# A change to a kernel

A Trainium2 kernel in raw Bass. Each change is traced through the code before it is run; then its result is given, and at the end why.

## The inputs

From the reference program:

~~~python
kernel_name = 'mk_hybrid_d1_jaxref_r8_2a3c00'
~~~

The reference program's inputs, by name, type and shape:

~~~text
L0_attn_a_x: float32 [8, 512, 128]
L0_attn_a_w_qkv: float32 [384, 128]
L0_attn_a_w_proj: float32 [128, 128]
L0_attn_a_b_proj: float32 [128]
L0_attn_b_W_in: float32 [772, 128]
L0_attn_b_conv_w: float32 [512, 4]
L0_attn_b_conv_b: float32 [512]
L0_attn_b_dt_bias: float32 [4]
L0_attn_b_A_log: float32 [4]
L0_attn_b_D: float32 [4]
L0_attn_b_norm_w: float32 [256]
L0_attn_b_W_out: float32 [128, 256]
L0_ffn_scale: float32 [128]
L0_ffn_gate_w: float32 [16, 128]
L0_ffn_gate_b: float32 [16]
L0_ffn_mlp1_w: float32 [16, 256, 128]
L0_ffn_mlp1_b: float32 [16, 256]
L0_ffn_mlp2_w: float32 [16, 128, 128]
L0_ffn_mlp2_b: float32 [16, 128]
~~~

## The kernel

This version passes the check below. Parts that the changes do not touch are left out, as marked.

~~~python
from contextlib import ExitStack
import numpy as np
import concourse.bass as bass
from concourse import mybir
F32 = mybir.dt.float32
F32R = mybir.dt.float32r
BF16 = mybir.dt.bfloat16
ALU = mybir.AluOpType
ACT = mybir.ActivationFunctionType
AX = mybir.AxisListType
P = 128
NB = 8
SEQ = 512
NT = SEQ // P
D = 128
NE = 16
TOPK = 4
I = 128
HEAD = 8
LN_EPS = 1e-5
ALPHA = 1.702
LIMIT = 7.0
CONV_W = 4
PAD = CONV_W
NH = 4
HD = 64
DI = NH * HD
NJ = 4
# ... lines 29 to 32 left out
PE_TILES = (0, 1)
DVE_TILES = (2, 3)
def build(nc, x, w_qkv, w_proj, b_proj, W_in, conv_w, conv_b, dt_bias, A_log, Dskip, norm_w, W_out,
          ffn_scale, gate_w, gate_b, mlp1_w, mlp1_b, mlp2_w, mlp2_b, out):
    with ExitStack() as ctx:
# ... lines 38 to 47 left out
        ident = sb("ident", [P, P])
        ones = sb("ones", [P, P])
        upto = sb("upto", [P, P])
        after = sb("after", [P, P])
# ... lines 52 to 58 left out
        b1_rows = sb("b1_rows", [NE, 2 * I])
# ... lines 60 to 64 left out
        vecs = sb("vecs", [P, 160])
        w1_hi = sb("w1_hi", [P, NE, I], F32R)
        w1_lo = sb("w1_lo", [P, NE, I], F32R)
        w2_hi = sb("w2_hi", [P, NE, D], F32R)
        w2_lo = sb("w2_lo", [P, NE, D], F32R)
        b1T = sb("b1T", [P, NE])
# ... lines 71 to 87 left out
        in_rows = sb("in_rows", [P, 6, D])
        dt_rows = sb("dt_rows", [NH, D])
        out_rows = sb("out_rows", [P, DI])
        conv_taps = sb("conv_taps", [P, NJ, CONV_W])
        col_rows = sb("col_rows", [NJ + 2, P])
        cols = sb("cols", [P, NJ + 2])
        conv_bias, norm_col = cols[:, 0:NJ], cols[:, NJ:]
        tapT = sb("tapT", [P, 2, len(PE_TILES), CONV_W, P], F32R)
        bcT = sb("bcT", [P, 2, len(DVE_TILES), P], F32R)
        zT = sb("zT", [P, 2, DI], F32R)
        dtT = sb("dtT", [P, 2, NH], F32R)
        outT = sb("outT", [P, 2, D])
        skip_diag = sb("skip_diag", [P, 2, P])
        neg_A = sb("neg_A", [P, NH])
        with ExitStack() as stage:
# ... lines 103 to 115 left out
            w2_rows = own("w2_rows", [P, NE, I])
            w1_rows = own("w1_rows", [P, NE, D])
            tap_rows = w1_rows.rearrange("p (k w) d -> p k w d", w=CONV_W)
# ... lines 119 to 151 left out
        ps = ctx.enter_context(nc.psum_tensor("ps", [P, 8, 512], F32))
        def bank(i):
            return ps[:, i, :]
# ... lines 155 to 158 left out
        w_ffn = sem("w_ffn")
# ... lines 160 to 162 left out
        consts_late = sem("consts_late")
# ... lines 164 to 166 left out
        prep2_ps = sem("prep2_ps")
        prep2_sb = sem("prep2_sb")
        prep2_hi = sem("prep2_hi")
# ... lines 170 to 173 left out
        N_LATE = 2
        VB, VG, VDT, VA, VD = 0, D, D + NE, D + NE + NH, D + NE + 2 * NH
        VEND = VD + NH
        b_proj_all = vecs[:, VB:VB + D]
        gate_b_all = vecs[:, VG:VG + NE]
        S1 = {n: sem("attn_" + n) for n in (
            "stats", "aggr", "rstd", "xn", "xnT_ps", "xnT", "q_ps", "q", "v_ps", "v", "scores", "max", "probs",
            "pT_ps", "pT", "o_ps", "rec", "o", "y_ps", "xb", "x1")}
# ... lines 182 to 192 left out
        R1, R2 = router_sems("router1_"), router_sems("router2_")
# ... lines 194 to 199 left out
            "g", "sq", "rms", "gn", "gT_ps", "gT", "o_ps", "x")}
        w_ssm = sem("w_ssm")
        taps_ready = sem("taps_ready")
        prep3_ps = sem("prep3_ps")
        prep3_sb = sem("prep3_sb")
# ... lines 205 to 211 stand in the diff
            if isinstance(value, int) and value <= 0:
                return
            eng.wait_ge(s, value)
        def skew_pairs(eng, step, before={}):
            for i in range(-1, 3):
                if i in before:
                    before[i]()
                step(i, i % 2, True, i >= 0, i >= 1, i >= 2)
            with eng.Fori(3, NB - 2, 2) as i:
                step(i, 1, True, True, True, True)
                step(i + 1, 0, True, True, True, True)
            step(NB - 1, (NB - 1) % 2, False, True, True, True)
        LAG = 3
        def done(F):
            return NB if F is F2 else 0
        def least(a, cap):
            return min(a, cap) if isinstance(a, int) else a
        @block.sync
        def _(eng):
# ... lines 231 to 235 left out
            eng.dma_start(w1_rows[:, :, :], mlp1_w.rearrange("e (i two) d -> i two e d", two=2)[:, 0]).then_inc(w_ffn, 16)
            eng.dma_start(w2_rows[:, :, :], mlp2_w.rearrange("e h i -> h e i")).then_inc(w_ffn, 16)
            eng.dma_start(b1_rows[:, :], mlp1_b).then_inc(w_ffn, 16)
# ... lines 239 to 241 left out
            eng.dma_start(in_rows[:, :, :], W_in[0:6 * P].rearrange("(m p) d -> p m d", p=P)).then_inc(w_ssm, 16)
            eng.dma_start(dt_rows[:, :], W_in[6 * P:]).then_inc(w_ssm, 16)
            eng.dma_start(out_rows[:, :], W_out).then_inc(w_ssm, 16)
            eng.dma_start(conv_taps[:, :, :], conv_w.rearrange("(j p) w -> p j w", p=P)).then_inc(w_ssm, 16)
            eng.dma_start(col_rows[0:NJ, :], conv_b.rearrange("(j p) -> j p", p=P)).then_inc(w_ssm, 16)
            eng.dma_start(col_rows[NJ:NJ + 2, :], norm_w.rearrange("(j p) -> j p", p=P)).then_inc(w_ssm, 16)
# ... lines 248 to 297 left out
        def _(eng):
            c = [0, 0]
            def const(ins, late=0):
                ins.then_inc((consts, consts_late)[late], 1)
# ... lines 302 to 310 left out
            def late_constants():
                const(eng.affine_select(out=upto[:, :], in_=ones[:, :], compare_op=ALU.is_ge, fill=0.0, base=0,
                                        pattern=[[1, P]], channel_multiplier=-1), 1)
                const(eng.affine_select(out=after[:, :], in_=ones[:, :], compare_op=ALU.is_gt, fill=0.0, base=0,
                                        pattern=[[-1, P]], channel_multiplier=1), 1)
                assert c[1] == N_LATE
            def ssm_weights():
                eng.wait_ge(w_ssm, 96)
                eng.wait_ge(prep_sb, 3)
                eng.wait_ge(prep2_ps, NE // 4)
                for k, j in enumerate(PE_TILES):
                    eng.tensor_tensor(tap_rows[:, k, :, :], in_rows[:, 2 + j, :].unsqueeze(1).to_broadcast([P, CONV_W, D]),
                                      conv_taps[:, j, :].unsqueeze(2).to_broadcast([P, CONV_W, D]),
                                      ALU.mult).then_inc(taps_ready, 1)
                for j in range(2):
                    eng.tensor_tensor(skip_diag[:, j, :].rearrange("c (h p) -> c h p", h=2),
                                      ident[:, :].rearrange("c (h p) -> c h p", h=2),
                                      vecs[:, VD + 2 * j:VD + 2 * j + 2].unsqueeze(2).to_broadcast([P, 2, HD]),
                                      ALU.mult).then_inc(taps_ready, 1)
            def router_chain(R, b):
# ... lines 331 to 340 left out
                tt(rt_small[:, 2, :], rt_small[:, 1, :], rt_small[:, 1, :], ALU.mult)
                tt(rt_small[:, 3, :], rt_small[:, 2, :], var, ALU.mult)
                tt(rt_small[:, 4, :], rt_small[:, 3, :], eps4[:, :], ALU.add)
                tt(rt_small[:, 5, :], rt_small[:, 4, :], mhalf4[:, :], ALU.pow)
                tt(rt_small[:, 6, :], rt_small[:, 5, :], rt_small[:, 1, :], ALU.mult)
                tt(rt_small[:, 7, :], rt_small[:, 1, :], ones[:, 0:NT], ALU.add)
                eng.tensor_tensor(rt_small[:, 8, :], rt_small[:, 1, :], rt_mv[:, :, 0], ALU.mult).then_inc(R["pool"], 1)
            def router_stash(R, b):
                eng.wait_ge(R["t"], b + 1).then_inc(passed, 1)
                eng.wait_ge(R["t_hi"], b + 1).then_inc(passed, 1)
                eng.tensor_tensor(ffn_lo[:, b, :], tT[:, :], ffn_hi[:, b, :].bitcast(F32),
                                  ALU.subtract).then_inc(R["stash"], 1)
# ... lines 353 to 358 left out
            def add_bias(b):
                eng.wait_ge(S1["xn"], NT * b + NT).then_inc(passed, 1)
                if isinstance(b, int) and b == 0:
# ... lines 362 to 365 left out
            def step(i, odd, first, second, third, fourth):
                if first:
                    ln1_chain(i + 1)
                    add_bias(i + 1)
                if fourth:
# ... lines 371 to 377 stand in the diff
                wait(eng, rows_hi, b + done(F) + 1)
                eng.tensor_tensor(rows_r[PSTEP:PSTEP + NE, b, :], rows_f[PSTEP:PSTEP + NE, :],
                                  rows_r[PSTEP:PSTEP + NE, b, :].bitcast(F32), ALU.subtract).then_inc(rows_lo, 1)
                wait(eng, rows_lo, b + done(F) + 1)
            def router_end(R):
# ... lines 383 to 388 left out
            lo = slice(2 * PSTEP, KR)
            eng.tensor_tensor(b2_st[lo, :], b2_rows[lo, :], b2_st[lo, :].bitcast(F32), ALU.subtract).then_inc(b2_split, 1)
            eng.wait_ge(b2_split, 2)
            rows_split(F1, 0)
            router_end(R1)
# ... lines 394 to 401 left out
            def ramps(b, par, c):
# ... lines 403 to 405 left out
                eng.tensor_tensor(ramp[:, c % 2, :, :], upto[:, :].unsqueeze(1).to_broadcast([P, NH, P]),
                                  dt_a[:, par, 1, c, :].unsqueeze(2).to_broadcast([P, NH, P]),
                                  ALU.mult).then_inc(M["ramp"], 1)
            def weigh(b, par, c):
# ... lines 410 to 414 left out
                eng.tensor_tensor(xw[:, c % 2, :].rearrange("s (h p) -> s h p", h=NH),
                                  xb_tok[:, c % 2, 0:2, :].rearrange("s j (h p) -> s (j h) p", p=HD),
                                  to_end[:, c % 2, :].unsqueeze(2).to_broadcast([P, NH, HD]),
                                  ALU.mult).then_inc(M["xw"], 1)
            def fade(b, par, c):
                wait(eng, M["state"], (NT - 1) * b + c)
                eng.tensor_tensor(state_d[:, :].rearrange("n (h p) -> n h p", h=NH),
                                  state[:, (c - 1) % 2, :].rearrange("n (h p) -> n h p", h=NH),
                                  decay[:, par, 1, c, :].unsqueeze(2).to_broadcast([P, NH, HD]),
                                  ALU.mult).then_inc(M["state_d"], 1)
            def gate(b, par, c):
# ... lines 426 to 429 left out
                eng.tensor_tensor(g[:, c % 2, :], y[:, c % 2, :], zs[:, par, c, :], ALU.mult).then_inc(M["g"], 1)
# ... lines 431 to 437 left out
            eng.wait_ge(prep3_sb, PREP3)
            def step(i, odd, first, second, third, fourth):
# ... lines 440 to 477 left out
        def _(eng):
# ... lines 479 to 482 left out
            eng.activation(a_qk[:, :], bank(0)[:, 0:D], ACT.Copy, scale=float(HEAD) ** -0.5).then_inc(prep_sb, 1)
            eng.wait_ge(prep_ps, 2)
            eng.activation(vpg[:, :], bank(1)[:, 0:2 * D + NE], ACT.Copy).then_inc(prep_sb, 1)
            eng.wait_ge(prep_ps, 3)
            eng.activation(vecs[:, 0:VEND], bank(2)[:, 0:VEND], ACT.Copy).then_inc(prep_sb, 1)
            def exps(b, r):
# ... lines 489 to 491 left out
                eng.activation(probs[:, r, :], bank(r), ACT.Exp, bias=neg_max[:, r:r + 1],
                               accum_out=row_sum[:, r:r + 1]).then_inc(S1["probs"], 1)
            def pT(b, r):
                wait(eng, S1["pT_ps"], NT * b + r + 1)
                wait(eng, S1["o_ps"], NT * (b - 1) + r + 1)
                eng.activation(probsT[:, r, :, :], bank(r).rearrange("k (t q) -> k t q", t=NT),
                               ACT.Copy).then_inc(S1["pT"], 1)
            def xnT_out(b, par):
# ... lines 500 to 502 left out
                eng.activation(xnT[:, par, :], bank(4), ACT.Copy).then_inc(S1["xnT"], 1)
            def q_out(b, par):
                wait(eng, S1["q_ps"], b + 1)
                wait(eng, S1["scores"], NT * (b - 1))
                eng.activation(qT[:, par, :], bank(4), ACT.Copy).then_inc(S1["q"], 1)
            def v_out(b, par):
                wait(eng, S1["v_ps"], b + 1)
                wait(eng, S1["o_ps"], NT * (b - 1))
                eng.activation(v[:, par, :, :], bank(6).rearrange("k (t h) -> k t h", t=NT), ACT.Copy).then_inc(S1["v"], 1)
            def attn_out(b, r):
# ... lines 513 to 515 left out
                eng.activation(attn[:, r, :], bank(5)[:, r * D:(r + 1) * D], ACT.Copy,
                               scale=row_rec[:, r:r + 1]).then_inc(S1["o"], 1)
            def router_t(R, b, at):
# ... lines 519 to 521 left out
                eng.activation(tT[:, :], bank(at), ACT.Copy, scale=scale_col[:, 0:1]).then_inc(R["t"], 1)
                eng.wait_ge(R["t"], b + 1).then_inc(passed, 1)
                eng.activation(ffn_hi[:, b, :], tT[:, :], ACT.Copy).then_inc(R["t_hi"], 1)
            def router_exp(R, b):
                wait(eng, R["shift"], b + 1)
                wait(eng, R["em"], b)
                eng.activation(rt_tmp[:, 1, :, :], rt_tmp[:, 0, :, :], ACT.Exp).then_inc(R["exp"], 1)
# ... lines 529 to 593 stand in the diff
                elif q == 4:
                    router_t(R, NB - 1, 7)
                elif q == 6:
                    router_exp(R, NB - 1)
                elif q == 7:
                    router_out(R, NB - 1, bank(7))
            router_t(R1, NB - 2, 7)
            router_exp(R1, NB - 2)
            eng.wait_ge(cleared, 5)
            eng.activation(top_col[:, :], limit_col[:, :], ACT.Silu, scale=ALPHA).then_inc(prep2_sb, 1)
            def split(F, b, q):
                wait(eng, F["s"], NQ * (b + done(F)) + q + 1)
                wait(eng, F["out"], NQ * (b + done(F)) + q + 1 - NR)
                eng.activation(s_hi[:, q % NR, :, :], s_ring[:, q % NR, :, :], ACT.Copy).then_inc(F["hi"], 1)
            def ffn(F, b, peeled, tail=False, after_pair=None):
                for q in range(NQ):
                    if q == LAG and (tail or not peeled):
                        wait(eng, F["out"], NQ * (b + done(F)))
                        wait(eng, F["back"], b + done(F) - 1)
                        eng.activation(acc_sb[:, :], bank(6), ACT.Copy).then_inc(F["acc_sb"], 1)
                    if not tail:
                        for e in (2 * q, 2 * q + 1):
                            wait(eng, F["h"], NE * (b + done(F)) + e + 1)
                            wait(eng, F["lo"], NQ * (b + done(F)) + q + 1 - NR)
                            eng.activation(s_ring[:, q % NR, e % 2, :], bank(e % 4), ACT.Silu, bias=b1T[:, e:e + 1],
                                           scale=ALPHA).then_inc(F["act"], 1)
# ... lines 620 to 625 left out
            eng.wait_ge(prep2_sb, 9)
            eng.wait_ge(prep3_sb, PREP3)
            ffn(F1, 0, True, after_pair=lambda q: router_rest(R1, q))
# ... lines 629 to 632 left out
            eng.wait_ge(prep3_sb, PREP3)
            def u_out(b):
                wait(eng, M["uT_ps"], b + 1)
                wait(eng, M["cv_ps"], NJ * b)
                wait(eng, M["dt_ps"], b)
                wait(eng, M["z_ps"], 2 * b)
                eng.activation(uT[:, 0, PAD:], bank(7), ACT.Copy).then_inc(M["uT"], 1)
            def conv_first(b, k):
                j = DVE_TILES[k]
                wait(eng, M["cv_ps"], NJ * b + k + 1)
                wait(eng, M["xs"], 3 * b)
                eng.activation(conv_acc[:, j, :], bank(7 - k), ACT.Identity, bias=conv_bias[:, j:j + 1],
                               scale=conv_taps[:, j, CONV_W - 1:CONV_W]).then_inc(M["tap"], 1)
            def conv_out(b):
                j = PE_TILES[0]
                wait(eng, M["cv_ps"], NJ * b + 3)
# ... lines 649 to 657 left out
            def xs_last(b, par):
                j = PE_TILES[1]
                wait(eng, M["cv_ps"], NJ * b + 4)
                wait(eng, M["y_ps"], NT * (b - 1))
                eng.activation(xs[:, par, j, :], bank(6), ACT.Silu, bias=conv_bias[:, j:j + 1]).then_inc(M["xs"], 1)
            def z_out(b, par, k):
                wait(eng, M["z_ps"], 2 * b + k + 1)
                wait(eng, M["g"], NT * (b - 1))
                eng.activation(zs[:, par, 2 * k:2 * k + 2, :], bank(6 + k).rearrange("t (c e) -> t c e", c=2),
                               ACT.Copy).then_inc(M["z_raw"], 1)
# ... lines 668 to 672 left out
            def dt_exp(b):
                wait(eng, M["dt_m"], b + 1)
                wait(eng, M["a"], b)
                eng.activation(dt_tmp[:, 2, :], dt_tmp[:, 1, :], ACT.Exp).then_inc(M["dt_u"], 1)
# ... lines 677 to 713 left out
            def step(i, odd, first, second, third, fourth):
# ... lines 715 to 777 left out
        def _(eng):
# ... lines 779 to 786 left out
            def xn_out(b):
                wait(eng, S1["rstd"], 2 * b + 2)
                wait(eng, S1["xnT_ps"], b)
                for r in range(NT):
                    eng.tensor_scalar(xn[:, r, :], X[:, b, r, :], ln1_mv[:, r, 0:1], ln1_rs[:, r:r + 1],
                                      ALU.subtract, ALU.mult).then_inc(S1["xn"], 1)
# ... lines 793 to 805 left out
            def router_stats(R, b, before):
                eng.wait_ge(before, b + 1).then_inc(passed, 1)
# ... lines 808 to 812 left out
            def router_norm(R, b):
                wait(eng, R["pool"], 9 * b + 9)
                wait(eng, R["t_ps"], b)
                for r in range(NT):
                    eng.tensor_scalar(t0[:, r, :], X[:, b, r, :], rt_mv[:, r, 0:1], rt_small[:, 6, r:r + 1],
                                      ALU.subtract, ALU.mult).then_inc(R["t0"], 1)
                eng.wait_ge(R["t0"], NT * b + NT).then_inc(passed, 1)
                for r in range(NT):
                    eng.tensor_scalar(X[:, b, r, :], X[:, b, r, :], rt_small[:, 7, r:r + 1], rt_small[:, 8, r:r + 1],
                                      ALU.mult, ALU.subtract).then_inc(R["xn"], 1)
# ... lines 823 to 828 left out
            def router_top(R, b):
# ... lines 830 to 836 left out
                eng.tensor_tensor(sh, logits[:, :, 0:NE], top8[:, :, 0:1].to_broadcast([P, NT, NE]),
                                  ALU.subtract).then_inc(R["shift"], 1)
# ... lines 839 to 843 left out
            def router_weights(R, b):
# ... lines 845 to 847 left out
                eng.tensor_tensor(em, ex, mk, ALU.mult).then_inc(R["em"], 1)
# ... lines 849 to 855 left out
                link(eng.reciprocal(rt_sum[:, 1, :], rt_sum[:, 0, :]))
                wait(eng, R["rt_ps"], b)
                eng.tensor_tensor(rt_w[:, :, 0:NE], em, rt_sum[:, 1, :].unsqueeze(2).to_broadcast([P, NT, NE]),
                                  ALU.mult).then_inc(R["w"], 1)
            for buffer, value in ((limit_col[:, :], LIMIT), (logits[:, :, NE:], LOWEST), (rt_w[:, :, :], 0.0),
# ... lines 861 to 866 stand in the diff
                if second:
                    maxes(i, 0)
                if first:
# ... lines 870 to 914 stand in the diff
                elif q == 3:
                    router_norm(R, NB - 1)
                elif q == 5:
                    router_lg(R, NB - 1, bank(7)[:, 0:NT * NE])
                    router_top(R, NB - 1)
                elif q == 6:
                    router_weights(R, NB - 1)
            x1_out(NB - 1)
            router_stats(R1, NB - 1, S1["x1"])
            router_lg(R1, NB - 2, bank(7)[:, 0:NT * NE])
            router_top(R1, NB - 2)
            def split(F, b, q):
                wait(eng, F["hi"], NQ * (b + done(F)) + q + 1)
                wait(eng, F["out"], NQ * (b + done(F)) + q + 1 - NR)
                eng.tensor_tensor(s_lo[:, q % NR, :, :], s_ring[:, q % NR, :, :], s_hi[:, q % NR, :, :].bitcast(F32),
                                  ALU.subtract).then_inc(F["lo"], 1)
            def ssm_stats(b, early=False):
                if isinstance(b, int) and b == 0 and not early:
# ... lines 933 to 939 left out
            def ssm_xn(b, early=False):
                if isinstance(b, int) and b == 0 and not early:
# ... lines 942 to 944 left out
                for r in range(NT):
                    eng.tensor_scalar(xn[:, r, :], X[:, b, r, :], ln1_mv[:, r, 0:1], ln1_rs[:, r:r + 1],
                                      ALU.subtract, ALU.mult).then_inc(M["xn"], 1)
# ... lines 948 to 951 left out
            def ffn(F, b, peeled, tail=False, after_pair=None):
                for q in range(NQ):
                    if q == LAG + 2 and not tail and not peeled:
                        add_sum(F, b - 1, 7)
                    if not tail:
                        wait(eng, F["act"], NE * (b + done(F)) + 2 * q + 2)
                        wait(eng, r_in[q % NR], 16 * (2 * (b + done(F)) + q // NR + 1))
                        eng.scalar_tensor_tensor(out=s_ring[:, q % NR, :, :], in0=s_ring[:, q % NR, :, :],
                                                 scalar=top_col[:, 0:1], in1=r_all[:, q % NR, :, :], op0=ALU.min,
                                                 op1=ALU.mult).then_inc(F["s"], 1)
# ... lines 962 to 967 left out
            eng.wait_ge(prep2_sb, 9)
# ... lines 969 to 975 left out
            eng.wait_ge(prep3_sb, PREP3)
            eng.tensor_scalar(neg_A[:, :], neg_A[:, :], -1.0, None, ALU.mult).then_inc(taps_ready, 1)
            def u_low(b):
                if isinstance(b, int) and b == 0:
                    eng.wait_ge(F1["lo"], NQ * NB)
                    eng.wait_ge(F1["out"], NQ * NB)
                    eng.memset(uT[:, :, 0:PAD].bitcast(F32), 0.0).then_inc(taps_ready, 1)
                wait(eng, M["uT"], b + 1)
                wait(eng, M["cv_ps"], NJ * b)
                wait(eng, M["dt_ps"], b)
                wait(eng, M["z_ps"], 2 * b)
                eng.tensor_tensor(uT[:, 1, PAD:], bank(7), uT[:, 0, PAD:].bitcast(F32),
                                  ALU.subtract).then_inc(M["u_lo"], 1)
            def conv_tap(b, k, s):
# ... lines 990 to 994 left out
                eng.scalar_tensor_tensor(out=conv_acc[:, j, s:], in0=bank(7 - k)[:, 0:SEQ - s],
                                         scalar=conv_taps[:, j, CONV_W - 1 - s:CONV_W - s], in1=conv_acc[:, j, s:],
                                         op0=ALU.mult, op1=ALU.add).then_inc(M["conv"], 1)
            def dt_arg(b):
                wait(eng, M["dt_ps"], b + 1)
                eng.tensor_tensor(dt_tmp[:, 0, :].rearrange("p (c h) -> p c h", h=NH),
                                  bank(4)[:, 0:NT * NH].rearrange("p (c h) -> p c h", h=NH),
                                  vecs[:, VDT:VDT + NH].unsqueeze(1).to_broadcast([P, NT, NH]), ALU.add).then_inc(M["dt_x"], 1)
# ... lines 1003 to 1080 left out
            def step(i, odd, first, second, third, fourth):
# ... lines 1082 to 1145 left out
            skew_pairs(eng, step, before={0: lambda: add_sum(F1, NB - 1, 0)})
# ... lines 1147 to 1159 left out
        def _(eng):
# ... lines 1161 to 1163 left out
            eng.transpose(bank(1)[:, 0:D], qkv_rows[:, 2, :], ident[:, :])
            eng.transpose(bank(1)[:, D:2 * D], proj_rows[:, :], ident[:, :])
            eng.transpose(bank(1)[:, 2 * D:2 * D + NE], gate_rows[:, :], ident[0:NE, 0:NE]).then_inc(prep_ps, 1)
            eng.wait_ge(w_vecs, 6 * 16)
            eng.matmul(bank(2)[:, 0:VEND], ones[0:1, :], vec_row[0:1, 0:VEND], start=True, stop=True).then_inc(prep_ps, 1)
            eng.wait_ge(prep_sb, 3)
# ... lines 1170 to 1180 stand in the diff
                wait(eng, S1["xn"], NT * b + NT)
                wait(eng, S1["q"], b)
                for r in range(NT):
                    mm = eng.transpose(bank(4)[:, r:SEQ:NT], xn[:, r, :], ident[:, :])
                mm.then_inc(S1["xnT_ps"], 1)
# ... lines 1186 to 1195 left out
            def p_turn(b, r):
                wait(eng, S1["probs"], NT * b + r + 1)
                for t in range(NT):
                    mm = eng.transpose(bank(r)[:, t * P:(t + 1) * P], probs[:, r, t * P:(t + 1) * P], ident[:, :])
                mm.then_inc(S1["pT_ps"], 1)
            def pv(b, par, r):
                wait(eng, S1["v"], b + 1)
                wait(eng, S1["o"], NT * b)
                wait(eng, S1["pT"], NT * b + r + 1)
# ... lines 1205 to 1208 left out
            def project(b):
                wait(eng, S1["o"], NT * b + NT)
                wait(eng, S1["v"], least(b + 2, NB))
                for r in range(NT):
                    mm = eng.matmul(bank(6)[:, r * D:(r + 1) * D], attn[:, r, :], wpT, start=True, stop=True)
# ... lines 1214 to 1219 stand in the diff
                mm.then_inc(R["t_ps"], 1)
            def router_logits(R, b, lg_bank, bank_free):
                wait(eng, R["t"], b + 1)
                bank_free()
                for r in range(NT):
                    mm = eng.matmul(lg_bank[:, r * NE:(r + 1) * NE], tT[:, r * P:(r + 1) * P], gateT, start=True, stop=True)
                mm.then_inc(R["lg_ps"], 1)
            def router_parts(R, b, rt_bank, bank_free):
# ... lines 1228 to 1237 stand in the diff
                    scores(i, odd, 2)
                if third:
# ... lines 1240 to 1296 stand in the diff
                elif q == 4:
                    router_turn(R, NB - 1, 7, lambda: wait(eng, R["route"], NB - 1))
                elif q == 5:
                    router_logits(R, NB - 1, bank(7), lambda: None)
                elif q == 7:
                    router_parts(R, NB - 1, bank(7), lambda: wait(eng, R["lg"], NB))
            project(NB - 1)
            router_turn(R1, NB - 2, 7, lambda: wait(eng, R1["route"], NB - 2))
            router_logits(R1, NB - 2, bank(7), lambda: None)
            def ffn_out(F, b, q):
                wait(eng, F["lo"], NQ * (b + done(F)) + q + 1)
                if q == 0:
                    wait(eng, F["acc_sb"], b + done(F))
                    if isinstance(b, int) and b == 0:
# ... lines 1311 to 1313 left out
                for k in range(2):
                    e, hi, lo = 2 * q + k, s_hi[:, q % NR, k, :], s_lo[:, q % NR, k, :]
                    eng.matmul(bank(6), w2_hi[:, e, :], hi, start=False, stop=False)
                    eng.matmul(bank(6), w2_hi[:, e, :], lo, start=False, stop=False)
                    mm = eng.matmul(bank(6), w2_lo[:, e, :], hi, start=False, stop=(e == NE - 1))
                mm.then_inc(F["out"], 1)
            def turn_sum(F, b, at):
                wait(eng, F["acc_sb"], b + done(F) + 1)
                wait(eng, F["x"], b + done(F))
                for r in range(NT):
                    mm = eng.transpose(bank(at)[:, r * P:(r + 1) * P], acc_sb[:, r * P:(r + 1) * P], ident[:, :])
                mm.then_inc(F["back"], 1)
            def ffn(F, b, peeled, tail=False, after_pair=None):
                for q in range(NQ):
                    if not tail:
                        for e in (2 * q, 2 * q + 1):
                            wait(eng, F["act"], NE * (b + done(F)) + e + 1 - 4)
                            if F is F2 and e == 3 and isinstance(b, int) and b == 0:
# ... lines 1332 to 1334 left out
                            eng.matmul(bank(e % 4), w1_lo[:, e, :], ffn_hi[:, b, :], start=False, stop=True).then_inc(F["h"], 1)
# ... lines 1336 to 1344 left out
            eng.wait_ge(prep2_sb, NE // 2)
            eng.wait_ge(b2_split, 2)
            eng.wait_ge(R1["stash"], 1)
            eng.wait_ge(R1["route"], 1)
            ffn(F1, 0, True, after_pair=lambda q: router_rest(R1, q))
            eng.wait_ge(R1["stash"], NB)
            eng.wait_ge(R1["route"], NB)
# ... lines 1352 to 1370 left out
            def project_in(b, k):
# ... lines 1372 to 1375 left out
                product(bank(7 - k), parts_of(bcT, k, slice(None)), parts_of(uT, slice(PAD, None))).then_inc(M["cv_ps"], 1)
            def conv(b, k, half):
                if half == 0:
                    if isinstance(b, int) and b == 0:
                        eng.wait_ge(taps_ready, PH + 4)
# ... lines 1381 to 1496 left out
            def step(i, odd, first, second, third, fourth):
# ... lines 1498 to 1603 left out
~~~

## The check

Each version is built for the chip and then run in the instruction-level simulator with its race detector on. The run must end, and the outputs must be finite and agree with the reference within bounds. A version can fail by a data race, a semaphore race, a deadlock, NaN or inf, wrong values, a read of memory that it has not written, or a refusal by the build. The simulator fills memory that was never written with NaN and refuses most reads of bytes that still belong to an earlier tile.

## Change 1, to the kernel above

~~~diff
--- before.py
+++ after.py
@@ -205,7 +205,8 @@
         prep3_hi = sem("prep3_hi")
         route_dram = [nc.dram_tensor(f"route{k}_dram", (NB, NE, SEQ), F32).ap() for k in (1, 2)]
         block = ctx.enter_context(nc.Block())
-        PREP3 = 6
+        PREP3 = 5
+        PREP_STEPS, PREP_EACH = 2, 6
         B1 = NH + NJ + 2
         PH = len(PE_TILES)
         def wait(eng, s, value):
@@ -371,7 +372,7 @@
                     router_stash(R1, i - 2)
                 if third:
                     router_chain(R1, i - 1)
-            skew_pairs(eng, step, before={1: late_constants, 2: ssm_weights})
+            skew_pairs(eng, step, before={1: lambda: (late_constants(), ssm_weights())})
             def rows_split(F, b):
                 wait(eng, rows_in, 48 * (b + done(F) + 1))
                 eng.tensor_copy(rows_r[:, b, :], rows_f[:, :]).then_inc(rows_hi, 1)
@@ -529,65 +530,78 @@
             def router_out(R, b, rt_bank):
                 eng.wait_ge(R["rt_ps"], b + 1).then_inc(passed, 1)
                 eng.activation(route_cols[:, b, :], rt_bank[:, 0:P], ACT.Copy).then_inc(R["route"], 1)
+            def prep(b, k):
+                if not (isinstance(b, int) and 0 <= b < PREP_STEPS):
+                    return
+                n = PREP_EACH * b + k
+                quad = n % 4
+                experts = slice(4 * quad, 4 * quad + 4)
+                if n < NE // 2:
+                    eng.wait_ge(prep2_ps, n + 1)
+                if n < NE // 4:
+                    eng.activation(w1_hi[:, experts, :], bank(7).rearrange("d (e i) -> d e i", e=4),
+                                   ACT.Copy).then_inc(prep2_hi, 1)
+                elif n < NE // 2:
+                    eng.activation(w2_hi[:, experts, :], bank(7).rearrange("i (e h) -> i e h", e=4),
+                                   ACT.Copy, scale=(LIMIT + 1.0) / ALPHA).then_inc(prep2_hi, 1)
+                elif n < NE // 2 + PH:
+                    j = n - NE // 2
+                    eng.wait_ge(prep3_ps, j + 1)
+                    eng.activation(tapT[:, 0, j, :, :], bank(7).rearrange("d (w c) -> d w c", w=CONV_W),
+                                   ACT.Copy).then_inc(prep3_hi, 1)
+                elif n == NE // 2 + PH:
+                    eng.wait_ge(prep3_ps, PH + 1)
+                    eng.activation(bcT[:, 0, :, :], bank(7)[:, 0:2 * P].rearrange("d (j c) -> d j c", j=2),
+                                   ACT.Copy).then_inc(prep3_hi, 1)
+                    eng.activation(zT[:, 0, :], bank(7)[:, 2 * P:4 * P], ACT.Copy).then_inc(prep3_hi, 1)
+                else:
+                    eng.wait_ge(prep3_ps, PH + 2)
+                    eng.activation(dtT[:, 0, :], bank(7)[:, 0:NH], ACT.Copy).then_inc(prep3_hi, 1)
+                    eng.activation(b1T[:, :], bank(7)[:, B1:B1 + NE], ACT.Copy, scale=ALPHA).then_inc(prep3_hi, 1)
+                    eng.activation(cols[:, :], bank(7)[:, NH:NH + NJ + 2], ACT.Copy).then_inc(prep3_hi, 1)
+                    eng.wait_ge(prep3_hi, PH + 5)
+                    for j in range(2):
+                        eng.activation(outT[:, j, :], bank(7)[:, P * (j + 1):P * (j + 2)], ACT.Copy,
+                                       scale=norm_col[:, j:j + 1]).then_inc(prep3_hi, 1)
+                    eng.activation(neg_A[:, :], vecs[:, VA:VA + NH], ACT.Exp).then_inc(prep3_hi, 1)
             def step(i, odd, first, second, third, fourth):
                 if fourth:
                     router_t(R1, i - 2, 7)
                 if second:
                     exps(i, 0)
                     exps(i, 1)
+                    prep(i, 0)
+                    prep(i, 1)
                 if first:
                     xnT_out(i + 1, 1 - odd)
                 if second:
                     pT(i, 0)
+                    prep(i, 2)
                 if first:
                     q_out(i + 1, 1 - odd)
                 if second:
                     exps(i, 2)
                     exps(i, 3)
+                    prep(i, 3)
                     pT(i, 1)
                 if fourth:
                     router_exp(R1, i - 2)
                 if second:
                     pT(i, 2)
+                    prep(i, 4)
                     pT(i, 3)
                     attn_out(i, 0)
                 if fourth:
                     router_out(R1, i - 2, bank(7))
                 if second:
                     attn_out(i, 1)
+                    prep(i, 5)
                     attn_out(i, 2)
                 if first:
                     v_out(i + 1, 1 - odd)
                 if second:
                     attn_out(i, 3)
-            def expert_weights_1():
-                for quad in range(NE // 4):
-                    eng.wait_ge(prep2_ps, quad + 1)
-                    eng.activation(w1_hi[:, 4 * quad:4 * quad + 4, :], bank(quad).rearrange("d (e i) -> d e i", e=4),
-                                   ACT.Copy).then_inc(prep2_hi, 1)
-            def expert_weights_2():
-                for quad in range(NE // 4):
-                    eng.wait_ge(prep2_ps, 4 + quad + 1)
-                    eng.activation(w2_hi[:, 4 * quad:4 * quad + 4, :], bank(quad).rearrange("i (e h) -> i e h", e=4),
-                                   ACT.Copy, scale=(LIMIT + 1.0) / ALPHA).then_inc(prep2_hi, 1)
-                for k in range(PH):
-                    eng.wait_ge(prep3_ps, k + 1)
-                    eng.activation(tapT[:, 0, k, :, :], bank(k).rearrange("d (w c) -> d w c", w=CONV_W),
-                                   ACT.Copy).then_inc(prep3_hi, 1)
-                eng.wait_ge(prep3_ps, PH + 1)
-                eng.activation(bcT[:, 0, :, :], bank(2)[:, 0:2 * P].rearrange("d (j c) -> d j c", j=2),
-                               ACT.Copy).then_inc(prep3_hi, 1)
-                eng.activation(zT[:, 0, :], bank(2)[:, 2 * P:4 * P], ACT.Copy).then_inc(prep3_hi, 1)
-                eng.wait_ge(prep3_ps, PH + 2)
-                eng.activation(dtT[:, 0, :], bank(3)[:, 0:NH], ACT.Copy).then_inc(prep3_hi, 1)
-                eng.activation(b1T[:, :], bank(3)[:, B1:B1 + NE], ACT.Copy, scale=ALPHA).then_inc(prep3_hi, 1)
-                eng.activation(cols[:, :], bank(3)[:, NH:NH + NJ + 2], ACT.Copy).then_inc(prep3_hi, 1)
-                eng.wait_ge(prep3_hi, PH + 5)
-                for j in range(2):
-                    eng.activation(outT[:, j, :], bank(3)[:, P * (j + 1):P * (j + 2)], ACT.Copy,
-                                   scale=norm_col[:, j:j + 1]).then_inc(prep3_hi, 1)
-                eng.activation(neg_A[:, :], vecs[:, VA:VA + NH], ACT.Exp).then_inc(prep3_sb, 1)
-            skew_pairs(eng, step, before={1: expert_weights_1, 2: expert_weights_2})
+            skew_pairs(eng, step)
             def router_rest(R, q):
                 if q == 2:
                     router_out(R, NB - 2, bank(7))
@@ -861,6 +875,36 @@
                                   (b2_rows[:, :], 0.0), (rows_f[:, :], 0.0)):
                 eng.memset(buffer, value).then_inc(cleared, 1)
             eng.wait_ge(x_first, 16)
+            def prep(b, k):
+                if not (isinstance(b, int) and 0 <= b < PREP_STEPS):
+                    return
+                n = PREP_EACH * b + k
+                quad = n % 4
+                experts = slice(4 * quad, 4 * quad + 4)
+                if n < NE // 2:
+                    eng.wait_ge(prep2_hi, n + 1)
+                if n < NE // 4:
+                    eng.tensor_tensor(w1_lo[:, experts, :], bank(7).rearrange("d (e i) -> d e i", e=4),
+                                      w1_hi[:, experts, :].bitcast(F32), ALU.subtract).then_inc(prep2_sb, 1)
+                elif n < NE // 2:
+                    eng.scalar_tensor_tensor(out=w2_lo[:, experts, :], in0=bank(7).rearrange("i (e h) -> i e h", e=4),
+                                             scalar=(LIMIT + 1.0) / ALPHA, in1=w2_hi[:, experts, :].bitcast(F32),
+                                             op0=ALU.mult, op1=ALU.subtract).then_inc(prep2_sb, 1)
+                elif n < NE // 2 + PH:
+                    j = n - NE // 2
+                    eng.wait_ge(prep3_hi, j + 1)
+                    eng.tensor_tensor(tapT[:, 1, j, :, :], bank(7).rearrange("d (w c) -> d w c", w=CONV_W),
+                                      tapT[:, 0, j, :, :].bitcast(F32), ALU.subtract).then_inc(prep3_sb, 1)
+                elif n == NE // 2 + PH:
+                    eng.wait_ge(prep3_hi, PH + 2)
+                    eng.tensor_tensor(bcT[:, 1, :, :], bank(7)[:, 0:2 * P].rearrange("d (j c) -> d j c", j=2),
+                                      bcT[:, 0, :, :].bitcast(F32), ALU.subtract).then_inc(prep3_sb, 1)
+                    eng.tensor_tensor(zT[:, 1, :], bank(7)[:, 2 * P:4 * P], zT[:, 0, :].bitcast(F32),
+                                      ALU.subtract).then_inc(prep3_sb, 1)
+                else:
+                    eng.wait_ge(prep3_hi, PH + 8)
+                    eng.tensor_tensor(dtT[:, 1, :], bank(7)[:, 0:NH], dtT[:, 0, :].bitcast(F32),
+                                      ALU.subtract).then_inc(prep3_sb, 1)
             def step(i, odd, first, second, third, fourth):
                 if first:
                     ln1_stats(i + 1)
@@ -870,45 +914,27 @@
                     xn_out(i + 1)
                 if second:
                     maxes(i, 1)
+                    prep(i, 0)
                     maxes(i, 2)
                 if third:
                     x1_out(i - 1)
                     router_stats(R1, i - 1, S1["x1"])
                 if second:
                     maxes(i, 3)
+                    prep(i, 1)
+                    prep(i, 2)
                 if fourth:
                     router_lg(R1, i - 2, bank(7)[:, 0:NT * NE])
                     router_top(R1, i - 2)
                     router_weights(R1, i - 2)
                 if second:
                     recip(i)
+                    prep(i, 3)
+                    prep(i, 4)
+                    prep(i, 5)
                 if third:
                     router_norm(R1, i - 1)
-            def expert_weights_1():
-                for quad in range(NE // 4):
-                    eng.wait_ge(prep2_hi, quad + 1)
-                    eng.tensor_tensor(w1_lo[:, 4 * quad:4 * quad + 4, :], bank(quad).rearrange("d (e i) -> d e i", e=4),
-                                      w1_hi[:, 4 * quad:4 * quad + 4, :].bitcast(F32), ALU.subtract).then_inc(prep2_sb, 1)
-            def expert_weights_2():
-                for quad in range(NE // 4):
-                    eng.wait_ge(prep2_hi, 4 + quad + 1)
-                    eng.scalar_tensor_tensor(out=w2_lo[:, 4 * quad:4 * quad + 4, :],
-                                             in0=bank(quad).rearrange("i (e h) -> i e h", e=4), scalar=(LIMIT + 1.0) / ALPHA,
-                                             in1=w2_hi[:, 4 * quad:4 * quad + 4, :].bitcast(F32), op0=ALU.mult,
-                                             op1=ALU.subtract).then_inc(prep2_sb, 1)
-                for k in range(PH):
-                    eng.wait_ge(prep3_hi, k + 1)
-                    eng.tensor_tensor(tapT[:, 1, k, :, :], bank(k).rearrange("d (w c) -> d w c", w=CONV_W),
-                                      tapT[:, 0, k, :, :].bitcast(F32), ALU.subtract).then_inc(prep3_sb, 1)
-                eng.wait_ge(prep3_hi, PH + 3)
-                eng.tensor_tensor(bcT[:, 1, :, :], bank(2)[:, 0:2 * P].rearrange("d (j c) -> d j c", j=2),
-                                  bcT[:, 0, :, :].bitcast(F32), ALU.subtract).then_inc(prep3_sb, 1)
-                eng.tensor_tensor(zT[:, 1, :], bank(2)[:, 2 * P:4 * P], zT[:, 0, :].bitcast(F32),
-                                  ALU.subtract).then_inc(prep3_sb, 1)
-                eng.wait_ge(prep3_hi, PH + 7)
-                eng.tensor_tensor(dtT[:, 1, :], bank(3)[:, 0:NH], dtT[:, 0, :].bitcast(F32),
-                                  ALU.subtract).then_inc(prep3_sb, 1)
-            skew_pairs(eng, step, before={1: expert_weights_1, 2: expert_weights_2})
+            skew_pairs(eng, step)
             def router_rest(R, q):
                 if q == 0:
                     router_weights(R, NB - 2)
@@ -1170,11 +1196,6 @@
             def scores(b, par, r):
                 wait(eng, S1["q"], b + 1)
                 wait(eng, S1["pT"], NT * (b - 1) + r + 1)
-                if isinstance(b, int) and b == 1:
-                    eng.wait_ge(prep2_sb, NE // 4)
-                if isinstance(b, int) and b == 2:
-                    eng.wait_ge(prep2_sb, NE // 2)
-                    eng.wait_ge(prep3_sb, PREP3)
                 eng.matmul(bank(r), qT[:, par, r * P:(r + 1) * P], xnT[:, par, :], start=True,
                            stop=True).then_inc(S1["scores"], 1)
             def xn_turn(b):
@@ -1214,6 +1235,8 @@
                 mm.then_inc(S1["y_ps"], 1)
             def router_turn(R, b, at, bank_free):
                 wait(eng, R["t0"], NT * b + NT)
+                if R is R1 and isinstance(b, int) and b == 0:
+                    eng.wait_ge(prep3_sb, PREP3)
                 bank_free()
                 for r in range(NT):
                     mm = eng.transpose(bank(at)[:, r * P:(r + 1) * P], t0[:, r, :], ident[:, :])
@@ -1228,10 +1251,45 @@
                 wait(eng, R["w"], b + 1)
                 bank_free()
                 eng.transpose(rt_bank[:, 0:P], rt_w[:, :, :].rearrange("p r e -> p (r e)"), ident[:, :]).then_inc(R["rt_ps"], 1)
+            def prep(b, k):
+                if not (isinstance(b, int) and 0 <= b < PREP_STEPS):
+                    return
+                n = PREP_EACH * b + k
+                if n == 0:
+                    eng.wait_ge(w_ffn, 48)
+                if n <= NE // 2:
+                    wait(eng, prep2_sb, n)
+                if n < NE // 2:
+                    rows = (w1_rows, w2_rows)[n // 4]
+                    for e in range(4):
+                        mm = eng.transpose(bank(7)[:, e * P:(e + 1) * P], rows[:, 4 * (n % 4) + e, :], ident[:, :])
+                    mm.then_inc(prep2_ps, 1)
+                elif n < NE // 2 + PH:
+                    j = n - NE // 2
+                    wait(eng, prep3_sb, j)
+                    eng.wait_ge(taps_ready, PH)
+                    eng.wait_ge(consts_late, N_LATE)
+                    for w in range(CONV_W):
+                        mm = eng.transpose(bank(7)[:, w * P:(w + 1) * P], tap_rows[:, j, w, :], ident[:, :])
+                    mm.then_inc(prep3_ps, 1)
+                elif n == NE // 2 + PH:
+                    eng.wait_ge(prep3_sb, PH)
+                    for x, j in enumerate((2 + DVE_TILES[0], 2 + DVE_TILES[1], 0, 1)):
+                        mm = eng.transpose(bank(7)[:, x * P:(x + 1) * P], in_rows[:, j, :], ident[:, :])
+                    mm.then_inc(prep3_ps, 1)
+                else:
+                    eng.wait_ge(prep3_sb, PH + 2)
+                    eng.transpose(bank(7)[:, 0:NH], dt_rows[:, :], ident[0:NH, 0:NH])
+                    eng.transpose(bank(7)[:, NH:NH + NJ + 2], col_rows[:, :], ident[0:NJ + 2, 0:NJ + 2])
+                    eng.transpose(bank(7)[:, B1:B1 + NE], b1_rows[:, 0:2 * I:2], ident[0:NE, 0:NE])
+                    for j in range(2):
+                        mm = eng.transpose(bank(7)[:, (j + 1) * P:(j + 2) * P], out_rows[:, j * P:(j + 1) * P], ident[:, :])
+                    mm.then_inc(prep3_ps, 1)
             def step(i, odd, first, second, third, fourth):
                 if second:
                     scores(i, odd, 0)
                     scores(i, odd, 1)
+                    prep(i, 0)
                 if fourth:
                     router_turn(R1, i - 2, 7, lambda: wait(eng, R1["route"], i - 2))
                 if second:
@@ -1240,57 +1298,32 @@
                     project(i - 1)
                 if second:
                     scores(i, odd, 3)
+                    prep(i, 1)
                 if first:
                     xn_turn(i + 1)
                 if second:
                     p_turn(i, 0)
+                    prep(i, 2)
                 if fourth:
                     router_logits(R1, i - 2, bank(7), lambda: None)
                 if second:
                     p_turn(i, 1)
+                    prep(i, 3)
                 if first:
                     q_proj(i + 1, 1 - odd)
                     v_proj(i + 1, 1 - odd)
+                    prep(i, 4)
                 if second:
                     pv(i, odd, 0)
                     p_turn(i, 2)
                     p_turn(i, 3)
+                    prep(i, 5)
                     pv(i, odd, 1)
                     pv(i, odd, 2)
                     pv(i, odd, 3)
                 if fourth:
                     router_parts(R1, i - 2, bank(7), lambda: wait(eng, R1["lg"], i - 1))
-            def expert_weights_1():
-                eng.wait_ge(w_ffn, 48)
-                eng.wait_ge(S1["pT"], NT)
-                for quad in range(NE // 4):
-                    for k in range(4):
-                        mm = eng.transpose(bank(quad)[:, k * P:(k + 1) * P], w1_rows[:, 4 * quad + k, :], ident[:, :])
-                    mm.then_inc(prep2_ps, 1)
-            def expert_weights_2():
-                eng.wait_ge(consts_late, N_LATE)
-                eng.wait_ge(S1["pT"], NT * 2)
-                for quad in range(NE // 4):
-                    eng.wait_ge(prep2_sb, quad + 1)
-                    for k in range(4):
-                        mm = eng.transpose(bank(quad)[:, k * P:(k + 1) * P], w2_rows[:, 4 * quad + k, :], ident[:, :])
-                    mm.then_inc(prep2_ps, 1)
-                eng.wait_ge(taps_ready, PH)
-                eng.wait_ge(prep2_sb, NE // 2)
-                for k in range(PH):
-                    for w in range(CONV_W):
-                        mm = eng.transpose(bank(k)[:, w * P:(w + 1) * P], tap_rows[:, k, w, :], ident[:, :])
-                    mm.then_inc(prep3_ps, 1)
-                for k, j in enumerate((2 + DVE_TILES[0], 2 + DVE_TILES[1], 0, 1)):
-                    mm = eng.transpose(bank(2)[:, k * P:(k + 1) * P], in_rows[:, j, :], ident[:, :])
-                mm.then_inc(prep3_ps, 1)
-                eng.transpose(bank(3)[:, 0:NH], dt_rows[:, :], ident[0:NH, 0:NH])
-                eng.transpose(bank(3)[:, NH:NH + NJ + 2], col_rows[:, :], ident[0:NJ + 2, 0:NJ + 2])
-                eng.transpose(bank(3)[:, B1:B1 + NE], b1_rows[:, 0:2 * I:2], ident[0:NE, 0:NE])
-                for j in range(2):
-                    mm = eng.transpose(bank(3)[:, (j + 1) * P:(j + 2) * P], out_rows[:, j * P:(j + 1) * P], ident[:, :])
-                mm.then_inc(prep3_ps, 1)
-            skew_pairs(eng, step, before={1: expert_weights_1, 2: expert_weights_2})
+            skew_pairs(eng, step)
             def router_rest(R, q):
                 if q == 1:
                     router_parts(R, NB - 2, bank(7), lambda: wait(eng, R["lg"], NB - 1))
~~~

### Trace

1. The hunks in order.
   - Constants: `PREP3` goes 6 to 5, and `PREP_STEPS, PREP_EACH = 2, 6` appear.
   - Pool: `ssm_weights` moves from before step 2 to before step 1.
   - ACT: a `prep(b, k)` with n = 6b + k in 0..11, all on bank 7, replaces the two bulk functions. It writes w1_hi, w2_hi, tapT, bcT, zT, dtT, b1T, cols, outT and neg_A. The neg_A increment moves from `prep3_sb` to `prep3_hi`.
   - DVE: the matching `prep` for the low halves, on `prep2_sb` and `prep3_sb`.
   - PE `scores`: the waits for b = 1 and b = 2 go.
   - PE `router_turn`: b = 0 gains a wait on `prep3_sb`.
   - PE: a matching `prep` replaces the bulk transposes into banks 0 to 3.

2. Which trips run prep? `skew_pairs` calls step(-1) with only `first`, then 0, 1 and 2 with int i. On PE, `prep(i, 4)` stands under `if first:`, so it is called with b = -1. The test `0 <= b < PREP_STEPS` returns there. Step 2 returns too, and inside `Fori` the index is not an int. Every engine therefore runs n = 0..5 in step 0 and n = 6..11 in step 1, in the same order.

3. Semaphore totals.
   - `prep2_ps`: PE gives 8. `prep2_hi`: ACT gives 8. `prep2_sb`: DVE gives 8, with top_col later making 9, as the waits for 9 expect.
   - `prep3_ps`: 2 taps, one for bc/z, one for the last, total 4 = PH + 2.
   - `prep3_hi`: taps 2, bc 3, z 4, dtT 5, b1T 6, cols 7, outT 8 and 9, neg_A 10.
   - `prep3_sb`: taps 2, bc 3, z 4, dtT 5.
   
   `PREP3 = 5` agrees. The DVE waits are 1, 2, PH + 2 = 4 and PH + 8 = 10, all reachable and each covering its high halves. ACT's own wait for PH + 5 = 7 orders cols before `norm_col` is read as a scale.

4. Does the lower PREP3 lose neg_A? DVE waits for prep3_hi 10 before the dtT subtraction that gives prep3_sb its fifth increment, and neg_A's Exp is number 10. So 5 implies neg_A and outT are complete. DVE's in-place `neg_A * -1` follows that wait.

   Neg_A reads vecs, written earlier by ACT itself. PE waits `prep_sb, 3` in its prologue and ACT then waits on PE's prep increments, so completion is ordered.

5. Bank 7 reuse between PE, ACT and DVE. For n in 1..8, PE runs `wait(eng, prep2_sb, n)`; for n = 9 it waits prep3_sb 1; n = 10 waits 2; n = 11 waits 4. Each is DVE's last read of the previous content. DVE reads only after ACT's increment, so ACT and DVE never read the bank together. In n = 10 both ACT copies complete at hi 4, before DVE begins. In n = 11 the last ACT read of bank 7 is outT, hi 9, before 10. PSUM collisions, which the Trainium skill's PSUM page says the chip does not arbitrate, are closed here.

6. Who else uses bank 7 in steps 0 and 1? Printed users in `step` are `router_turn`, `router_logits` and `router_parts` on PE, `router_t` and `router_out` on ACT and `router_lg` on DVE, all under `fourth`, first true at step 2. Scores use 0 to 3, xn and q use 4, attn 5, v and project 6. Lines 1186 to 1195 and 1205 to 1208 are left out; the readers `q_out` and `v_out` name banks 4 and 6, and `attn_out` names 5. At step 2, `router_turn(R1, 0)` waits `prep3_sb, PREP3` before writing bank 7, which closes the handover.

7. Step 0 by hand, looking for a cycle.
   - PE: scores 0, 1, prep 0. DVE: maxes 0, xn_out(1), maxes 1, prep 0. ACT: exps 0, 1, prep 0, prep 1. Sb reaches 1.
   - PE: scores 2, 3, prep 1 (sb 1). ACT prep 1 gives hi 2; DVE does maxes 2, 3, prep 1, giving sb 2.
   - PE: xn_turn(1) (xn 8, from xn_out(1)), p_turn 0, prep 2. ACT: xnT_out(1), pT 0, prep 2. DVE prep 2: sb 3.
   - PE: p_turn 1, prep 3 (sb 3), q_proj(1), v_proj(1), then prep 4, needing sb 4. DVE's prep 3 stands after `recip(0)`, which needs exps 2 and 3, and those stand after q_out(1). q_proj(1) precedes prep 4 on PE, so ACT passes, does exps 2, 3 and prep 3, and DVE gives sb 4.
   - PE: prep 4, pv 0, p_turn 2, 3, prep 5 (sb 5). ACT: pT 1, pT 2, prep 4; pT 2 needs p_turn 2, issued before prep 5. DVE prep 4 gives sb 5.
   - PE: prep 5, pv 1, 2, 3. ACT: pT 3, attn_out 0, attn_out 1, prep 5. Sb 6. No cycle.

8. Step 1 by hand.
   - Pool first runs late_constants and then ssm_weights, which waits prep2_ps 4 (reached in step 0) and w_ssm 96 from DMAs, then ln1_chain(2). Sync lines 239 to 241 are left out; the printed DMAs show no wait.
   - PE n = 6 needs sb 6; then scores 2, project(0) (o 4 and v 2, both from step 0), scores 3, n = 7 needing sb 7. DVE n = 6 stands right after maxes 1, so it is reached.
   - DVE x1_out(0) needs project(0), which precedes n = 7 on PE. Then maxes 3 and n = 7: sb 8.
   - PE: xn_turn(2), p_turn 0, n = 8 (sb 8, taps_ready 2, consts_late 2). ACT n = 8 after pT 0; DVE n = 8 before recip(1).
   - PE: p_turn 1, n = 9 (prep3_sb 1), q_proj(2), v_proj(2), n = 10 (prep3_sb 2, behind recip(1)). ACT gets q_out(2), exps 2, 3 and n = 9, so recip(1) and DVE n = 9 go.
   - PE: pv 0, p_turn 2, 3, n = 11 (prep3_sb 4). ACT n = 10 follows pT 2, whose turn is already issued. ACT attn_out 0 and 1 each need all of pv 0 to 3, and pv 1, 2 and 3 are issued after n = 11 on PE, which does not wait for attn_out. ACT n = 11 then runs, DVE reaches 5, and router_norm(0) gives t0 for step 2.
   
   This drains.

9. Does Pool overwrite w1_rows too soon? `tap_rows` is a view of w1_rows. Pool waits `prep2_ps, NE // 4`, the fourth increment, carried by the last w1 transpose; the tensor-engine page says matmuls complete in program order. PE reads tap_rows only after taps_ready 2, and that Pool chain carries w_ssm 96 for in_rows, dt_rows, col_rows and out_rows. b1_rows is covered by w_ffn 48.

10. Removed score waits: banks 0 to 3 no longer hold weights, and `pT` still guards them. Staging memory may be reused by later tensors (lines 119 to 151 left out). The first newly written router buffers in step 2, tT and ffn_hi, follow `t_ps`, and so also follow the new PREP3 wait.

    The other consumers wait on PE for prep2_sb 8 and on ACT for prep2_sb 9 and PREP3. top_col's increment comes from ACT after step 2, whose t_ps already implies sb 8, so it cannot stand in for DVE's eighth.

11. Operands: each DVE instruction has one PSUM input and one SBUF input. Columns in n = 11 are 0:4, 4:10, 10:26 and 128:384, disjoint and inside 512. w1 and w2 quads come from n % 4, rows from n // 4 = 0 or 1. The local `x` in PE's prep shadows harmlessly.

12. Weighing: no fault found. The riskiest new access is the router's first write of bank 7, closed by `eng.wait_ge(prep3_sb, PREP3)` in `router_turn`; the interleaving order, the likeliest place for a deadlock, drains in both steps. The residue is in unseen lines. The forecast is a pass.

Verdict before the run: it passes the check (chance of passing: 88 in 100).

### Result

The version passed the check.

## Why change 1 passed

A near version failed with a data race:

~~~text
PsumBankConflict: PSUM bank conflict (core 0): Activation READ(ps) and the earlier PE WRITE(ps) both use PSUM bank 7, partitions 0-31, and nothing orders them: the earlier instruction is PE instruction #24 and engine Activation is only synchronized with PE instructions through #20.
Prior Instruction I-6132 :  PE Matmult out=[dt.float32@ps_set+3968:[[4096, 128], [1, 128]]] in=[dt.float32@ident_set:[[128, 128], [1, 128]], dt.float32@w1_rows_set+384:[[2048, 128], [1, 128]]] start_tensor_calc=True stop_tensor_calc=True is_transpose=True tile_size=(128, 128) tile_position=(0, 0)  update:S[prep2_ps]++1
[cut]
~~~

From that version to this one:

~~~diff
--- before.py
+++ after.py
@@ -532,5 +532,5 @@
                 eng.activation(route_cols[:, b, :], rt_bank[:, 0:P], ACT.Copy).then_inc(R["route"], 1)
             def prep(b, k):
-                if not isinstance(b, int) or b >= PREP_STEPS:
+                if not (isinstance(b, int) and 0 <= b < PREP_STEPS):
                     return
                 n = PREP_EACH * b + k
@@ -877,5 +877,5 @@
             eng.wait_ge(x_first, 16)
             def prep(b, k):
-                if not isinstance(b, int) or b >= PREP_STEPS:
+                if not (isinstance(b, int) and 0 <= b < PREP_STEPS):
                     return
                 n = PREP_EACH * b + k
@@ -1253,8 +1253,8 @@
                 eng.transpose(rt_bank[:, 0:P], rt_w[:, :, :].rearrange("p r e -> p (r e)"), ident[:, :]).then_inc(R["rt_ps"], 1)
             def prep(b, k):
-                if not isinstance(b, int) or b >= PREP_STEPS:
+                if not (isinstance(b, int) and 0 <= b < PREP_STEPS):
                     return
                 n = PREP_EACH * b + k
-                if n < NE // 2:
+                if n == 0:
                     eng.wait_ge(w_ffn, 48)
                 if n <= NE // 2:
~~~

The delicate place is PE's `prep(i, 4)`, which stands under `if first:` while every other printed `prep` call, on all three engines, stands under `if second:`. `skew_pairs` starts with `step(-1, ...)` where only `first` is true, so PE alone calls `prep(-1, 4)`. The test `0 <= b < PREP_STEPS` returns there; the counts of PE, ACT and DVE then agree at n = 0 to 11.

The near version tested only `b >= PREP_STEPS`. PE went on with n = -6 + 4 = -2: `wait(eng, prep2_sb, n)` returns for a non-positive value, Python's `-2 // 4` is -1 and picks `w2_rows`, and four transposes into bank 7 end with an extra increment of `prep2_ps`. ACT's n = 0 wait for 1 was then met by that group. The message fits: the unordered PE write is to `ps_set+3968`, which is bank 7 (3584) plus 384, from `w1_rows_set+384`, the fourth transpose of n = 0. ACT is synchronized through #20, the write is #24.

The deciding rule, stated by the message and by the skill's PSUM page, is that two engines on one bank and quadrant need an order. In the passing version that order is a `prep2_ps` count made only by real groups, after which DVE's `prep2_sb` releases the bank. What the near version would do on a chip was not run.

The trace in hindsight. Step 2 decided it: it found that `prep(i, 4)` under `if first:` is called with b = -1, and that the guard returns. Steps 3 and 5 then made the counts and the bank 7 handovers agree, and steps 7 and 8 drained both interleavings; the pass settles the deadlock doubt for the simulator.

Recounted: `prep2_ps` 8, `prep3_hi` 10, `prep3_sb` 5, `w_ssm` 96.

Step 12 named the router's first write of bank 7 as riskiest; the near run shows the guard is also critical. Steps 6, 8 and 10 leaned partly on left-out lines, namely the bodies of some PE functions, sync's queue and the staging layout.

To carry over. When prologue work is split into numbered pieces called from a skewed loop, check every call site's guard for the trip with index -1, on each engine separately: a call under a different condition can add an increment that meets another engine's wait one piece early.
